# A change to a kernel

A Trainium2 kernel in Tile. Each change is traced through the code before it is run; then its result is given, and at the end why.

## The inputs

From the reference program:

~~~python
kernel_name = 'mk_conv_preact_d2_conv_nchw512_ad2af8'
~~~

The reference program's inputs, by name, type and shape:

~~~text
x: float32 [8, 512, 32, 32]
L0_conv_cv1_w: float32 [512, 512, 1, 1]
L0_conv_cv1_bn: float32 [4, 512]
L0_conv_cv2_w: float32 [512, 1024, 1, 1]
L0_conv_cv2_bn: float32 [4, 512]
L0_conv_m_cv1_w: float32 [2, 256, 256, 3, 3]
L0_conv_m_cv1_bn: float32 [2, 4, 256]
L0_conv_m_qkv_w: float32 [2, 768, 256, 1, 1]
L0_conv_m_rw: float32 [2, 1, 4, 64, 1, 32]
L0_conv_m_rh: float32 [2, 1, 4, 64, 32, 1]
L0_conv_m_cv2_w: float32 [2, 256, 256, 1, 1]
L0_conv_m_cv2_bn: float32 [2, 4, 256]
L1_conv_dw_w: float32 [512, 1, 3, 3]
L1_conv_dw_b: float32 [512]
L1_conv_bn1_g: float32 [512]
L1_conv_bn1_b: float32 [512]
L1_conv_bn1_m: float32 [512]
L1_conv_bn1_v: float32 [512]
L1_conv_pw_w: float32 [512, 512, 1, 1]
L1_conv_pw_b: float32 [512]
L1_conv_bn2_g: float32 [512]
L1_conv_bn2_b: float32 [512]
L1_conv_bn2_m: float32 [512]
L1_conv_bn2_v: float32 [512]
~~~

## The kernel

This version passes the check below. Parts that the changes do not touch are left out, as marked.

~~~python
from contextlib import ExitStack
import numpy as np
import concourse.bass as bass
import concourse.tile as tile
from concourse import mybir
from concourse._compat import with_exitstack
from concourse.masks import make_identity
F32 = mybir.dt.float32
AF = mybir.ActivationFunctionType
ALU = mybir.AluOpType
AX = mybir.AxisListType
P = 128
B, C, F = 8, 512, 32
HW = F * F
KC = C // P
C2 = 256
HEADS, HD = 4, 64
GROUP = 16
NBN = 24
BN0, BN1, BN2, BN3, BN4, BN5 = 0, 4, 8, 12, 16, 20
# ... lines 21 to 27 stand in the diff
    (m, range(a, b), range(2))
    for m, a, b in ((0, 4, 6), (1, 3, 6), (0, 6, 8), (1, 6, 8), (2, 0, 3), (2, 3, 5), (2, 5, 8), (3, 0, 4), (3, 4, 8))
]
LAST_PARTS = [
    (m, range(a, b), range(2))
    for m, a, b in ((0, 0, 6), (1, 0, 2), (0, 6, 8), (1, 2, 5), (1, 5, 7), (1, 7, 8), (2, 0, 3), (2, 3, 5), (2, 5, 8))
# ... lines 34 to 49 stand in the diff
    w s e p w s sc e p s e p w sc w*3 h z n nr*2 Q nr*2 ns z Q sc*2 nc m*2 ma mr ma mr m ma nc m
    ma mr gm mr gd Q gv u A Q x u i A x i gp i*2 Q gb ga*4 Q im id Q iv A Q x ip i*2 ib b bm t*3
# ... lines 52 to 66 stand in the diff
    ns e nc w s h s p w z w e p s e w s p e*2 p sc s w e p*2 w s sc e p w*3 h n nr*4 ns z
"""
TAIL = """
    Q*2 K r2 nc r0 Q r2 sc Q m r0 sc K m*2 ma nc mr ma m r0*2 ma mr r1*2 mr Q*3 ma mr r2 r1*2 u0
    r2 a0 u1 gm a1 gd Q x1 u0 r3 gv x0 gp r3*2 u0 Q r3 gb u0*2 Q u0 a0 i a0 ga Q i x0*2 ga Q i
    u0 a0 i im id ga Q iv ip u1 x0 Q u1*2 ib u1 b a1 x1 bm Q ga u1 t a1 i t Q x1 u1 i*2 a1 t i t
    x1
"""
LAST = """
    Q sc nc*2 m ma m sc m*2 ma rg ma mr*2 ma mr*2 Q*2 A x Q i*2 im id rg iv ip ib b bm Q*2 t A x
# ... lines 77 to 80 left out
class InOrder:
    def __init__(self, tc, engine):
        self.tc, self.engine, self.last = tc, engine, None
    def __getattr__(self, name):
        method = getattr(self.engine, name)
        def call(*args, **kwargs):
            made = method(*args, **kwargs)
            if self.last is not None:
# ... lines 89 to 91 left out
                self.tc.add_manual_dep(made.ins, self.last, how, reason="in_order")
# ... lines 93 to 116 left out
):
    nc = Engines(tc)
    const = ctx.enter_context(tc.tile_pool(name="const", bufs=1))
    workp = ctx.enter_context(tc.tile_pool(name="work", bufs=NWORK))
    ringp = ctx.enter_context(tc.tile_pool(name="ring", bufs=NRING))
    dram = ctx.enter_context(tc.tile_pool(name="dram", bufs=1, space=bass.MemoryType.DRAM))
    small = ctx.enter_context(tc.tile_pool(name="small", bufs=4))
    ps_big = ctx.enter_context(tc.tile_pool(name="ps_big", bufs=2, space=bass.MemoryType.PSUM))
    ps_acc = ctx.enter_context(tc.tile_pool(name="ps_acc", bufs=3, space=bass.MemoryType.PSUM))
    ps_mm = ctx.enter_context(tc.tile_pool(name="ps_mm", bufs=1, space=bass.MemoryType.PSUM))
    def const_tile(shape, name):
        return const.tile(shape, F32, tag=name, name=name)
    def work_tile(name):
        return workp.tile([P, HW], F32, tag="work", name=name)
    def big_tile(name):
        return ps_big.tile([P, 2, 512], F32, tag="big", name=name)
# ... lines 133 to 136 left out
    x_all = const_tile([P, KC, HW], "xt")
    xt = [x_all[:, c, :] for c in range(KC)]
    h_all = const_tile([P, KC, HW], "ht")
    ht = [h_all[:, c, :] for c in range(KC)]
    def load_chunk(dst, b, c):
        nc.sync.dma_start(dst[c], x[b, c * P : (c + 1) * P, :])
    def load(dst, b):
        for c in range(KC):
            load_chunk(dst, b, c)
# ... lines 146 to 149 left out
    nc.scalar.dma_start(v_sb, vecs)
    w1_sb = const_tile([P, KC, C], "w1_sb")
# ... lines 152 to 164 stand in the diff
    s_dram = [
        [
            dram.tile([P, len(q), 4, P], F32, tag=f"s{p}_{i}", name=f"s{p}")
# ... lines 168 to 171 left out
    PRODUCTS = ("a11", "a12", "s2", "s1", "s3", "a22", "s4")
    q_dram = [
        [dram.tile([P, 7, 2, P], F32, tag=f"q{i}_{p}", name=f"q{i}") for p in range(2)]
# ... lines 175 to 180 left out
    def load_raw(l, dy):
        nc.sync.dma_start(raw[l][dy], wm1[:, l, 3 * dy : 3 * dy + 3])
    for l in range(2):
        for dy in range(3):
            load_raw(l, dy)
    r_dram = [dram.tile([P, 2, HW], F32, tag=f"r{l}", name="r") for l in range(2)]
    ones = const_tile([P, 32], "ones")
    nc.gpsimd.memset(ones, 1.0)
    rng = const_tile([P, B * 2 * HEADS], "rng")
    rng_used = [0]
    warm = const_tile([P, 2], "warm")
# ... lines 192 to 202 stand in the diff
        nc.vector.tensor_scalar(sc[:, BN4:], bn[:, 3, BN4:], 1e-5, None, ALU.add)
        nc.gpsimd.tensor_tensor(sc, sc, mhalf, ALU.pow)
        yield
        nc.vector.tensor_tensor(sc, sc, bn[:, 0, :], ALU.mult)
        nc.vector.tensor_tensor(bi, bn[:, 2, :], sc, ALU.mult)
        nc.vector.tensor_tensor(bi, bn[:, 1, :], bi, ALU.subtract)
# ... lines 209 to 215 stand in the diff
    rh = v_sb[:, V_RH : V_RH + 4 * F].rearrange("p (l m h) -> p l m h", l=2, h=F)
    def act(o, i, func, n):
        nc.scalar.activation(o, i, func, bias=bi[:, n : n + 1], scale=sc[:, n : n + 1])
    def img(ap):
        return ap.rearrange("p (h w) -> p h w", w=F)
# ... lines 221 to 233 stand in the diff
    def add(name, *pieces):
        todo.setdefault(name, []).extend(pieces)
    def go(plan, without=()):
        for word in plan.split():
            name, _, n = word.partition("*")
            if name in without:
# ... lines 240 to 246 stand in the diff
        def halves(t):
            return kc2(t[:, : 2 * C2]), kc2(t[:, 2 * C2 :])
        def along_rows(j, dy):
            g = [kc2(raw[l][dy][:, 2 * C2 * t : 2 * C2 * (t + 1)]) for t in range(3)]
            t = planes[j, dy] = work_tile("uplane")
            p, q = halves(t)
            if j == 2:
                nc.scalar.mul(p, g[0], 1.5)
                nc.scalar.mul(q, g[2], 6.0)
                return
            a, _ = halves(work_tile("wtmp"))
            if j == 0:
                tt(a, g[0], g[2], ALU.add)
                tt(p, a, g[1], ALU.add)
                tt(q, a, g[1], ALU.subtract)
            else:
# ... lines 263 to 295 stand in the diff
    ring = []
    def ring_sources():
        for b in range(B):
            for l in range(2):
# ... lines 300 to 306 stand in the diff
                    for m in range(2):
                        yield w2[:, :, m * P : (m + 1) * P], 1024
            if 0 < b < B - 1:
# ... lines 310 to 312 left out
                continue
            for m in range(KC):
# ... lines 315 to 321 stand in the diff
                continue
            if holds and len(sources) <= holds[0]:
                waiting[0] += 1
                continue
            src = sources.pop(0)
            t = ringp.tile([P, 2048], F32, tag="ring", name="wring")
            o = t[:, : src[1]]
            if src[1] == 1024:
                o = o.rearrange("p (k o) -> p k o", o=P)
            nc.sync.dma_start(o, src[0])
# ... lines 332 to 343 left out
    def group_norm(names, src, dst, chunks):
        n = len(chunks)
        mv = small.tile([P, n, 2], F32, tag=f"mv{n}", name="mv", bufs=2)
        gm, rs, nb, d = (
            small.tile([P, n], F32, tag=f"{t}{n}", name=t, bufs=2) for t in ("gm", "rs", "nb", "d")
        )
        st, ps = {}, {}
# ... lines 351 to 376 left out
        work = (
            [lambda i=i, c=c, h=h: stats(i, c, h) for i, c in enumerate(chunks) for h in range(2)],
            [mean_sums],
            [means],
            [deviation_sums],
            [deviations],
# ... lines 383 to 392 left out
    def by_quarters(rights, names, pairs):
        src, sums = rights
# ... lines 395 to 412 left out
    def one_pair(right, kinds, finish):
        banks, kept, w = {}, [], []
# ... lines 415 to 448 left out
    def layer1_front(groups, last=False):
# ... lines 450 to 457 left out
        def tap(c, t):
            dst, src = img(ht[c]), img(norm[c])
            dy, dx = t // 3 - 1, t % 3 - 1
            o = dst[:, max(0, -dy) : F - max(0, dy), max(0, -dx) : F - max(0, dx)]
            i = src[:, max(0, dy) : F - max(0, -dy), max(0, dx) : F - max(0, -dx)]
            nc.vector.scalar_tensor_tensor(o, i, dw[:, c, t : t + 1], o, ALU.mult, ALU.add)
# ... lines 464 to 481 left out
    def layer1_back(b):
        box, banks, keep = {}, {}, {}
        def bank(m, n):
            if (m, n) not in banks:
# ... lines 486 to 488 left out
                elif (m, n) == (2, 1):
                    banks[m, n] = ps_mm.tile([P, 512], F32, tag="mm", name="ps_pw")
# ... lines 491 to 493 left out
        def part(m, n, ks):
# ... lines 495 to 502 left out
        def close(m, n, ps=None):
# ... lines 504 to 519 left out
        if b < B - 1:
            pairs = [lambda ps, low, n, p=p: close(2 * p + low, n, ps) for p in range(2)]
# ... lines 522 to 530 left out
    def cv1(order):
        open_, banks = {}, {}
        def first(m, ks):
            if m not in open_:
                open_[m] = big_tile("ps_cv1")
            for k in ks:
                for n in range(2):
                    nc.tensor.matmul(
                        open_[m][:, n, :],
                        w1_sb[:, k, m * P : (m + 1) * P],
                        pt[k][:, n * 512 : (n + 1) * 512],
                        start=(k == 0),
# ... lines 543 to 549 stand in the diff
                nc.tensor.matmul(
                    banks[m, n],
                    w1_sb[:, k, m * P : (m + 1) * P],
                    pt[k][:, n * 512 : (n + 1) * 512],
                    start=(k == 0),
# ... lines 555 to 655 stand in the diff
                ab = inner_planes[m].rearrange("p (j i n) -> p j i n", j=2, i=2)
                sd = half_sums[m] = work_tile("sd")
                x, y = (
                    sd[:, i * 512 : (i + 1) * 512].rearrange("p (j n) -> p j n", j=2)
                    for i in range(2)
                )
                tt(x, ab[:, :, 0], ab[:, :, 1], ALU.add)
                tt(y, ab[:, :, 0], ab[:, :, 1], ALU.subtract)
                return
            sd, y = half_sums.pop(m), work_tile("y")
# ... lines 666 to 672 left out
        def ends(m):
            pc = outer_planes[m][:, :512]
            e = ys[m].rearrange("p (r n) -> p r n", r=4)[:, 0:4:3]
            tt(e, e, pc.rearrange("p (r n) -> p r n", r=2), ALU.subtract)
        def close(m):
            n = 2 * l + m
            nc.scalar.activation(
                z[:, m, :],
# ... lines 681 to 704 stand in the diff
        wt, tiles, values = [], {}, {}
        def weights():
            if not wt:
                wt.append(ring.pop(0)[:, : 6 * C2].rearrange("p (k o) -> p k o", k=2))
            return wt[0]
        def products(m, k):
            w = weights()
            if m not in tiles:
                tiles[m] = big_tile("ps_qk")
            for n in range(2):
                nc.tensor.matmul(
                    tiles[m][:, n, :],
                    w[:, k, m * P : (m + 1) * P],
                    z[:, k, n * 512 : (n + 1) * 512],
                    start=(k == 0),
# ... lines 720 to 725 stand in the diff
            nc.gpsimd.dma_start(kr[:, m, :], r_dram[l][:, m], accum_op=ALU.add)
# ... lines 727 to 741 stand in the diff
                values[g] = ps_big.tile([P, 4, C2], F32, tag="big", name="ps_v")
# ... lines 743 to 769 left out
    def attention():
        last = HW // P - 1
        steps = [(m, ih, jt) for m in range(2) for ih in range(2) for jt in range(HW // P)]
        pss, es, sm, accs, rs, dns, rr, parts = {}, {}, {}, {}, {}, {}, {}, {}
# ... lines 774 to 810 left out
        def part(m, ih):
            t = parts[m, ih] = work_tile("part")[:, :512]
# ... lines 813 to 829 left out
            wide = rs[m] = work_tile("rw")
# ... lines 831 to 833 left out
        def check(m, src):
            n = rng_used[0]
            rng_used[0] += 1
            src = dns[m] if src == 0 else rr[m][:, :512]
            nc.scalar.activation(rr[m][:, 512:], src, AF.Copy, accum_out=rng[:, n : n + 1])
        def scale(m, ih):
            c = slice(ih * 512, (ih + 1) * 512)
            nc.vector.tensor_tensor(z[:, m, c], z[:, m, c], rs[m][:, c], ALU.mult)
        both = [(m, ih) for m in range(2) for ih in range(2)]
# ... lines 843 to 854 left out
    def cv2m(l):
        banks, ts = {}, {}
        order = [(n, m) for n in range(2) for m in range(2)]
        def products(n, m):
            banks[n, m] = bank_tile("ps_m2")
            for k in range(2):
                nc.tensor.matmul(
                    banks[n, m],
                    wm2_sb[:, l, k, m * P : (m + 1) * P],
                    z[:, k, n * 512 : (n + 1) * 512],
# ... lines 865 to 877 stand in the diff
        open_, begun, ts = {}, dict(partial), {}
# ... lines 879 to 885 stand in the diff
                open_[m] = big_tile("ps_cv2"), ring.pop(0)
            ps, wt = open_[m]
# ... lines 888 to 896 left out
        def keep(m):
            nc.scalar.copy(ht[m], flat(open_.pop(m)[0]))
        def products(m, ks, ns):
            some(m, ks, ns, begun.get(m, 0), 2 * KC - 1)
            if 2 * KC - 1 in ks and ns[-1] == 1:
                ring_load()
        def add_begun(m):
            nc.vector.tensor_tensor(ht[m], flat(open_[m][0]), ht[m], ALU.add)
        def norm(m, q, n):
            if q == 0:
# ... lines 907 to 914 stand in the diff
            if n == 1:
                nc.vector.tensor_tensor(xt[m], ts[m], xt[m], ALU.add)
                return
            to_rows(m, q, ts[m][:, q * 512 : (q + 1) * 512])
        add("Q", *[lambda m=m, n=n: begin(m, n) for m, n in partial])
        add("K", *[lambda m=m: keep(m) for m, n in partial])
        add("Q", *[lambda m=m, ks=ks, ns=ns: products(m, ks, ns) for m, ks, ns in parts])
        add("u", *[lambda m=m: add_begun(m) for m, n in partial])
        last = [(m, 0, 1) for m in range(KC - 1)] + [(KC - 1, q, pieces) for q in range(pieces)]
# ... lines 924 to 931 stand in the diff
        a = {
            f"a{1 + o}{1 + i}": w[:, 4 * i : 4 * i + 4, o * P : (o + 1) * P]
# ... lines 934 to 936 left out
        def store(name):
            i = name not in QUARTERS[0]
            nc.sync.dma_start(s_dram[p][i][:, QUARTERS[i].index(name)], a[name])
# ... lines 940 to 954 left out
    def combine_more(i, src):
        w = h_all[:, 2:, :].rearrange("p a b -> p (a b)").rearrange("p (k o) -> p k o", o=C)
        v = w.rearrange("p k (r low o) -> p k r low o", r=2, low=2)
        tiles = {}
        def part(name, r):
# ... lines 960 to 963 left out
        def store(name):
            for p in range(2):
                r = 1 - p if i == 0 else p
                nc.sync.dma_start(q_dram[i][p][:, PRODUCTS.index(name)], part(name, r))
# ... lines 968 to 971 left out
        def sums(names, how):
            t = work_tile("scomb").rearrange("p (q r k o) -> p q r k o", q=2, r=2, o=P)
            for j, (name, (x, y, op)) in enumerate(zip(names, how)):
                tiles[name] = t[:, j]
                for r in range(2):
                    nc.vector.tensor_tensor(part(name, r), part(x, r), part(y, r), op)
                store(name)
        add(
            "cw",
            load,
            lambda: sums(("s1", "s2"), (("a21", "a22", ALU.add), ("s1", "a11", ALU.subtract))),
            lambda: sums(("s3", "s4"), (("a11", "a21", ALU.subtract), ("a12", "s2", ALU.subtract))),
        )
    def quartered():
# ... lines 986 to 997 stand in the diff
            [part(4 * i + c, n) for c in range(4)] for i in range(2) for n in range(2)
        )
        t1, t2, t3 = (chunks(t.rearrange("p a b -> p (a b)")) for t in (kr, z, vt))
        t4 = []
        def less(o, x, y, c):
            if not o:
                o.extend(chunks(work_tile("t4")) + chunks(work_tile("t4")))
            nc.vector.tensor_tensor(o[c], x[c], y[c], ALU.subtract)
# ... lines 1006 to 1008 left out
        tiles, banks, kept, outs = {}, {}, {}, {}
# ... lines 1010 to 1032 left out
                kept["first"] = work_tile("part2")
# ... lines 1034 to 1044 left out
                outs[m] = work_tile("c2")
# ... lines 1046 to 1087 left out
    for b in range(B):
        first, last = b == 0, b == B - 1
        if first:
# ... lines 1091 to 1100 left out
            def released():
                holds.pop(0)
                n, waiting[0] = waiting[0], 0
# ... lines 1104 to 1147 left out
):
# ... lines 1149 to 1152 left out
    small = ctx.enter_context(tc.tile_pool(name="g_small", bufs=4))
    ps_big = ctx.enter_context(tc.tile_pool(name="gps_big", bufs=2, space=bass.MemoryType.PSUM))
    ps_t = ctx.enter_context(tc.tile_pool(name="gps_t", bufs=2, space=bass.MemoryType.PSUM))
    ps_mm = ctx.enter_context(tc.tile_pool(name="gps_mm", bufs=2, space=bass.MemoryType.PSUM))
    def const_tile(shape, name):
        return const.tile(shape, F32, tag=name, name=name)
    pt = [const_tile([P, HW], f"pt{c}") for c in range(KC)]
    xt = [const_tile([P, HW], f"xt{c}") for c in range(KC)]
# ... lines 1161 to 1184 left out
    y0 = const_tile([P, 2, HW], "y0")
    yp = [const_tile([P, 2, F + 2, F + 2], f"yp{l}") for l in range(2)]
# ... lines 1187 to 1189 left out
    qy = const_tile([P, 2, HW], "qy")
    kr = const_tile([P, 2, HW], "kr")
    vt = const_tile([P, HW // P, C2], "vt")
    at = [const_tile([P, 4, 512], f"at{i}") for i in range(2)]
    bn = v_sb[:, V_BN : V_BN + 4 * NBN].rearrange("p (f n) -> p f n", n=NBN)
    sc = const_tile([P, NBN], "sc")
# ... lines 1196 to 1202 left out
    ab = const_tile([P, 8], "ab")
    nc.vector.tensor_tensor(ab, v_sb[:, V_AB : V_AB + 8], sc[:, BN4:], ALU.mult)
    nc.vector.tensor_tensor(bi[:, BN4:], bi[:, BN4:], ab, ALU.add)
    dw = v_sb[:, V_DW : V_DW + 9 * KC].rearrange("p (c t) -> p c t", t=9)
    rw = v_sb[:, V_RW : V_RW + 4 * F].rearrange("p (l m w) -> p l m w", l=2, w=F)
    rh = v_sb[:, V_RH : V_RH + 4 * F].rearrange("p (l m h) -> p l m h", l=2, h=F)
    def act(o, i, func, n):
        nc.scalar.activation(o, i, func, bias=bi[:, n : n + 1], scale=sc[:, n : n + 1])
    def img(ap):
        return ap.rearrange("p (h w) -> p h w", w=F)
    def flat(ps):
        return ps.rearrange("p n f -> p (n f)")
    def inner(t, m):
        return t[:, m, 1 : F + 1, 1 : F + 1]
    def group_norm(src, dst):
        mv = small.tile([P, KC, 2], F32, tag="mv", name="mv", bufs=2)
        gm = small.tile([P, KC], F32, tag="gm", name="gm", bufs=2)
# ... lines 1220 to 1241 left out
        work = [lambda c=c: stats(c) for c in range(KC)]
# ... lines 1243 to 1246 left out
        work = group_norm(xt, pt)
# ... lines 1248 to 1251 left out
            def tap(t, c=c, src=src, dst=dst):
                dy, dx = t // 3 - 1, t % 3 - 1
                o = dst[:, max(0, -dy) : F - max(0, dy), max(0, -dx) : F - max(0, dx)]
                i = src[:, max(0, dy) : F - max(0, -dy), max(0, dx) : F - max(0, -dx)]
                nc.vector.scalar_tensor_tensor(o, i, dw[:, c, t : t + 1], o, ALU.mult, ALU.add)
# ... lines 1257 to 1303 left out
        src = yp[l]
# ... lines 1305 to 1358 left out
        work = list(work)
# ... lines 1360 to 1467 left out
def conv_stack_kernel(tc, *args):
    nc = tc.nc
    with tc.tile_pool(name="flagp", bufs=1) as flagp:
# ... lines 1471 to 1530 left out
~~~

## The check

Each version is built for the chip and then run in the instruction-level simulator with its race detector on. The run must end, and the outputs must be finite and agree with the reference within bounds. A version can fail by a data race, a semaphore race, a deadlock, NaN or inf, wrong values, a read of memory that it has not written, or a refusal by the build. The simulator fills memory that was never written with NaN and refuses most reads of bytes that still belong to an earlier tile. Tile gives a tile its slot at its first write; tiles of one tag take their slots in the order in which the code first writes them, while other ready work may be reordered; a deadlock over slots is found when the kernel is built.

## Change 1, to the kernel above

~~~diff
--- before.py
+++ after.py
@@ -21,7 +21,7 @@
 V_BN, V_AB, V_DW, V_RW, V_RH = 0, 96, 104, 140, 268
 V_N = 396
 LIMIT = 1e20
-PITCH = F // 4 + 1
+ROWS = F // 4 * (F // 4 + 1)
 NWORK = 11
 NRING = 5
 FIRST_PARTS = [
@@ -34,16 +34,13 @@
 ] + [(3, range(4), (0,)), (3, range(4, 8), (0,)), (3, range(8), (1,))]
 PREPARATION = ("dp", "g", "gm", "gd", "gv", "gp", "gb", "ga")
 FIRST = """
-    g*6 gm gd gv g gp g gb gm gd ga gv ga c gp fo gb c ta0 ga ta0 ga ta0 ti0 fo ta2 to0*2 c
-    ti0*2 ca ta2*2 c rl ca ta1*3 ti2 ti1 to1 d ti1 d y ya to1 ti1 y ya ti2 to2 d y ti2 d to2 rl
-    ya y d*2 ya d P Rc R P d*3 Rc R d*2 P Rc R B P Rc R B*2 P*2 Rc R E Ez B Rc R E Ez k*2 X k dw
-    ta0 ka k kp ka ta0*2 v kp ti0 v va ti0 v ti0 q v va ta1 q ta1 qa q*2 qa ta1 s e s e p to0 s
-    e p w to0 s e w*2 ti1 s e p ti1*2 p s e p w s to1 s e p w e p w s w to1 ta2 e s e w h p z
-    ta2 s e p ta2 s ti2 e w*2 s e w ti2 to2 ti2 s e w s e to2 w s e w s e w s e rh p w p*5 h z
+    g*6 gm gd gv g gp g gb gm gd ga gv ga c gp fo gb c ta0 ga ta0 ga ta0 ti0*2 fo ti0 ta2 c ti0*3 ca to0*2 ta2*2 c rl ca ti2*6 ta1 to2 dr*2 ta1*2 dr*2 to2 ti1 y dr*2 ti1 dr*2 ya ti1 dr*2 ti1 dr*2 ti1*2 to1 dr*2 y ya to1 dr*2 d*3 rl y ya P Rc P Rc*2 d R*2 P Rc d R*2 d y ya P Rc P Rc*2 d R*2 P Rc d R*2 d P Rc P Rc*2 B*2 R*2 P Rc E B*2 Ez R*2 E Ez k*2 X k dw
+    ta0 ka k kp ka ta0*2 v kp ti0*2 v va ti0*2 v ti0*2 q v va ta1 q ta1 qa q*2 qa ta1 s e s e p to0 s
+    e p w to0 s e w*2 ti1*2 s e p ti1*4 p s e p w s to1 s e p w e p w s w to1 ta2 e s e w h p z
+    ta2 s e p ta2 s ti2*2 e w*2 s e w ti2*4 to2 s e w s e to2 w s e w s e w s e rh p w p*5 h z
     s*2 w e*2 n s e w p s p w nr e p w nr*2 s e nc s nr e ns p w s e p w*2 nc s e p w h z s e s
     w s*2 p*2 e w p e*2 p sc p w sc s w e p w s e p w*3 h z n nr*4 ns nc sc Q K m ma sc dp mr
-    m*2 ma mr m ma mr ma mr d*4 Q nc K d*3 P d P Rc R d*2 Rc R d*2 P Rc R P*2 Rc B R B P Rc R E
-    Ez Rc B*2 R E Ez k X dx k*3 ka*2 kp*2 v*2 q v*2 va*2 cw*3 rk cw q*2 qa q qa s*2 e*2 p s e p
+    m*2 ma mr m ma mr ma mr dr*8 Q dr*8 nc K d*3 P Rc P Rc*2 d R*2 P Rc d R*2 d P Rc P Rc*2 d R*2 P Rc d R*2 d P Rc P Rc*2 B*2 R*2 P Rc E B*2 Ez R*2 E Ez k X dx k*3 ka*2 kp*2 v*2 q v*2 va*2 cw*3 rk cw q*2 qa q qa s*2 e*2 p s e p
     w s e w s p cw*2 e s e w s e p rk p w s e p*2 s e w s e g*2 w*2 p w h z s e w cw s e p*2
     cw*2 rk s e w*2 s e w s*2 p e rk w p s e g w p g p s*2 e g w g e*2 p w h z p s w e g p w n
     nr s e nr p w g s e s p w nr e s e w p w*2 s nr p e s e w h ns p s e p nc*2 s w e p w s e p
@@ -52,15 +49,13 @@
     Q A t x i*2
 """
 HEAD = """
-    t c*2 t b im id bm c ca iv t ip t l t*2 ib lr b t*3 c bm ca b y d y bm d ya d*2 ya d*3 y P d
-    Rc R d*2 P Rc R d ya P d Rc R B P Rc R P B*2 Rc R E P Ez Rc B R E Ez y k*3 ya k ka X lp ka
+    t c*2 t b im id bm c ca iv t ip t l t*2 ib lr b t*3 c bm ca dr*8 b y dr*4 y bm dr*4 ya d*3 ya P Rc P Rc*2 d R*2 P Rc d R*2 d y P Rc P Rc*2 d R*2 P ya Rc d R*2 d P Rc P Rc*2 B*2 R*2 P Rc E B*2 Ez R*2 E Ez y k*3 ya k ka X lp ka
     kd*2 t*5 v*2 l t va v*2 va t lr q*2 t*2 lp t q qa s q e qa s e p s t e w t s e w l s*2 p*2 w
     e*2 p w s p e s w t s w t e s e p lr e p w*2 h z s e p w s t w s p s e p e*2 w*2 p s e w s t
     e p s w p s e w e t p*2 w lp t h z s*2 e*2 w s*2 n e p*2 e w*2 s nr s p e w nr e p s e w nr
     s nr t p ns l w e p*2 w lr lp w ot h s e s w p ot w s w s e*2 p*2 e w p s e w s e ot p*2 z
     sc w nc w*2 h n nc o O nr ok Ok z nr*2 sc nr ns o ou oa O*2 Ou sc Oa m sc nc m*2 ma*2 m ma
-    mr ot mr ma mr o nc mr ou d Ou o O d ou Ou o d O ou*2 oa Ou*2 d Oa o O P d*2 Rc d*3 R P d*2
-    Rc R d P Rc P R B Rc P B Rc P R B*2 Rc R ou E oa Ou R Oa o O dp E Ez*2 X k v k v ou oa Ou
+    mr ot mr ma mr o nc mr ou dr*4 Ou o O dr*4 ou Ou o dr*4 O ou*2 oa Ou*2 dr*4 Oa o O d*3 P Rc P Rc*2 d R*2 P Rc d R*2 d P Rc P Rc*2 d R*2 P Rc d R*2 d P Rc P Rc*2 B*2 R*2 ou oa Ou Oa P Rc E B*2 Ez R*2 o O dp E Ez X k v k v ou oa Ou
     fr*2 Oa ka kd f*2 fr*2 f*2 dx va k v*2 k va q*4 ka kd qa*2 s*3 e*2 p e w p s e w s*2 e*2 p*3
     w s*2 g e*2 w*2 s p e w*2 s e w p s*2 h g e g p w s w z p e*2 s w e g*2 s*2 w*2 p e*2 g p*3
     g s w*2 e p s e w h s*2 e*2 p z p w*2 s p e p s n nr*3 w e s g e p w p s w*3 e p s nc e nr s
@@ -152,13 +147,13 @@
     nc.sync.dma_start(w1_sb, w1)
     wm2_sb = const_tile([P, 2, 2, C2], "wm2_sb")
     y0 = const_tile([P, 2, HW], "y0")
-    yp = [const_tile([P, 4, 2, F, PITCH], f"yp{l}") for l in range(2)]
+    yp = [const_tile([P, 2, 4, 4, ROWS], f"yp{l}") for l in range(2)]
     z = const_tile([P, 2, HW], "z")
     qy = const_tile([P, 2, HW], "qy")
     kr = const_tile([P, 2, HW], "kr")
     vt = const_tile([P, HW // P, C2], "vt")
     u_dram = [
-        [dram.tile([P, 2, 4, 2, P], F32, tag=f"u{l}_{i}", name=f"u{l}") for i in range(6)]
+        [dram.tile([P, 4, 2, 2, P], F32, tag=f"u{l}_{i}", name=f"u{l}") for i in range(9)]
         for l in range(2)
     ]
     QUARTERS = (("a11", "s1", "a12"), ("s2", "s3", "a22", "s4"))
@@ -192,11 +187,12 @@
     nc.gpsimd.memset(warm, 0.0)
     mhalf = const_tile([P, NBN], "mhalf")
     nc.gpsimd.memset(mhalf, -0.5)
+    vrows = const_tile([P, 6, 8, HD], "vrows")
     for t in yp:
         nc.gpsimd.memset(t, 0.0)
     sc = const_tile([P, NBN], "sc")
     bi = const_tile([P, NBN], "bi")
-    sc12 = const_tile([P, 4], "sc12")
+    sc36 = const_tile([P, 4], "sc36")
     def fold_norms():
         bn = v_sb[:, V_BN : V_BN + 4 * NBN].rearrange("p (f n) -> p f n", n=NBN)
         nc.vector.tensor_scalar(sc[:, :BN4], bn[:, 3, :BN4], 1e-3, None, ALU.add)
@@ -209,7 +205,7 @@
         ab = const_tile([P, 8], "ab")
         nc.vector.tensor_tensor(ab, v_sb[:, V_AB : V_AB + 8], sc[:, BN4:], ALU.mult)
         nc.vector.tensor_tensor(bi[:, BN4:], bi[:, BN4:], ab, ALU.add)
-        nc.vector.tensor_scalar(sc12, sc[:, BN2 : BN2 + 4], -1.0 / 12.0, None, ALU.mult)
+        nc.vector.tensor_scalar(sc36, sc[:, BN2 : BN2 + 4], 1.0 / 36.0, None, ALU.mult)
         yield
     dw = v_sb[:, V_DW : V_DW + 9 * KC].rearrange("p (c t) -> p c t", t=9)
     rw = v_sb[:, V_RW : V_RW + 4 * F].rearrange("p (l m w) -> p l m w", l=2, w=F)
@@ -221,13 +217,15 @@
     def flat(ps):
         return ps.rearrange("p n f -> p (n f)")
     def by_phase(ap):
-        return ap.rearrange("p (h t r) -> p r h t", t=F // 4, r=4)
+        return ap.rearrange("p (i q t r) -> p r q i t", q=4, t=F // 4, r=4)
     def phases(ap):
-        return ap.rearrange("p (r h t) -> p r h t", h=F, t=F // 4)
-    def rows(ap):
-        return ap.rearrange("p (q t) -> p q t", t=F // 4)
-    def inner(t, m):
-        return t[:, :, m, :, : F // 4]
+        return ap.rearrange("p (r q i t) -> p r q i t", q=4, i=F // 4, t=F // 4)
+    def half_of(l, m, n):
+        if l == 0:
+            t = yp[0][:, m, :, 2 * n : 2 * n + 2, F // 4 :]
+        else:
+            t = yp[1][:, n].rearrange("p q (r k) x -> p q r k x", k=2)[:, :, :, m, F // 4 :]
+        return t.rearrange("p q r x -> p r q x")
     def kc2(ap):
         return ap.rearrange("p (m c) -> p m c", m=2)
     todo = {}
@@ -240,7 +238,7 @@
                 continue
             for _ in range(int(n or 1)):
                 todo[name].pop(0)()
-    PAIRS = ((1, 2), (3, 4), (0, 5))
+    UNITS = [(0, k) for k in (1, 3, 2, 4, 0, 5)] + [(1, k) for k in (0, 5, 1, 3, 2, 4)]
     def transform_weights(l, outer_queue):
         tt, stt = nc.vector.tensor_tensor, nc.vector.scalar_tensor_tensor
         planes = {}
@@ -263,33 +261,45 @@
                 stt(a, g[2], 4.0, g[0], ALU.mult, ALU.add)
                 stt(p, g[1], 2.0, a, ALU.mult, ALU.add)
                 stt(q, g[1], -2.0, a, ALU.mult, ALU.add)
-        def store(j, c, t, queue=nc.sync):
+        def store(j, k, t, queue=nc.sync):
             for m in range(2):
+                n = UNITS.index((m, k))
                 src = t.rearrange("p (i m x) -> p i m x", i=2, m=2)[:, :, m]
-                dst = u_dram[l][2 * j + m][:, :, c].rearrange("p i k o -> p i (k o)")
+                dst = u_dram[l][3 * j + n // 4][:, n % 4].rearrange("p i k o -> p i (k o)")
                 queue.dma_start(dst, src)
         box = {}
         def inner_rows(j, step):
-            if step == 0:
+            first, mid, last = (planes[j, dy] for dy in range(3))
+            if step in (0, 3):
                 t = box[j] = work_tile("ucomp")
-                tt(t, planes[j, 0], planes[j, 2], ALU.add)
-            elif step == 1:
+                if step == 0:
+                    tt(t, first, last, ALU.add)
+                else:
+                    stt(t, last, 4.0, first, ALU.mult, ALU.add)
+            elif step in (1, 4):
                 u = work_tile("ucomp")
-                tt(u, box[j], planes[j, 1], ALU.add)
-                store(j, 1, u)
+                if step == 1:
+                    tt(u, box[j], mid, ALU.add)
+                else:
+                    stt(u, mid, 2.0, box[j], ALU.mult, ALU.add)
+                store(j, step // 3 * 2 + 1, u)
             else:
                 t = box.pop(j)
-                tt(t, t, planes.pop((j, 1)), ALU.subtract)
-                store(j, 2, t)
-        def outer_rows(j, c, dy):
+                if step == 2:
+                    tt(t, t, mid, ALU.subtract)
+                else:
+                    stt(t, mid, -2.0, t, ALU.mult, ALU.add)
+                    planes.pop((j, 1))
+                store(j, step // 3 * 2 + 2, t)
+        def outer_rows(j, k, dy):
             t = planes.pop((j, dy))
-            nc.scalar.mul(t, t, 2.0)
-            store(j, c, t, outer_queue)
+            nc.scalar.mul(t, t, 1.5 if k == 0 else 6.0)
+            store(j, k, t, outer_queue)
         return (
             [[lambda j=j, dy=dy: along_rows(j, dy) for dy in range(3)] for j in range(3)],
-            [[lambda j=j, i=i: inner_rows(j, i) for i in range(3)] for j in range(3)],
+            [[lambda j=j, i=i: inner_rows(j, i) for i in range(6)] for j in range(3)],
             [
-                [lambda j=j, c=c, dy=dy: outer_rows(j, c, dy) for c, dy in ((0, 0), (3, 2))]
+                [lambda j=j, k=k, dy=dy: outer_rows(j, k, dy) for k, dy in ((0, 0), (5, 2))]
                 for j in range(3)
             ],
         )
@@ -300,7 +310,7 @@
                 if b and l:
                     for p in range(2):
                         yield q_dram[1][p].rearrange("p q k o -> p (q k o)"), 1792
-                for i in range(6):
+                for i in range(9):
                     yield u_dram[l][i].rearrange("p a b c d -> p (a b c d)"), 2048
                 yield wqkv[:, l].rearrange("p k o -> p (k o)"), 1536
                 if b == l == 0:
@@ -315,7 +325,7 @@
                 yield w2[:, :, m * P : (m + 1) * P], 1024
         yield wpw.rearrange("p k o -> p (k o)"), 2048
     sources = list(ring_sources())
-    holds, waiting = [len(sources) - 9], [0]
+    holds, waiting = [len(sources) - 12], [0]
     def ring_load(n=1):
         for _ in range(n):
             if not sources:
@@ -543,7 +553,8 @@
                         stop=(k == KC - 1),
                     )
         def first_end(m):
-            act(inner(yp[0], m - 2), by_phase(flat(open_.pop(m))), AF.Silu, BN0 + m)
+            out = yp[0][:, m - 2, :, :, F // 4 :].rearrange("p q r (i t) -> p r q i t", t=F // 4)
+            act(out, by_phase(flat(open_.pop(m))), AF.Silu, BN0 + m)
         def half(m, n):
             banks[m, n] = bank_tile("ps_y0")
             for k in range(KC):
@@ -555,101 +566,159 @@
                     stop=(k == KC - 1),
                 )
         def half_end(m, n):
-            dst = phases(y0[:, m, :])[:, :, n * 16 : n * 16 + 16]
+            dst = phases(y0[:, m, :])[:, :, :, n * 4 : n * 4 + 4]
             act(dst, by_phase(banks.pop((m, n))), AF.Silu, BN0 + m)
         add("c", *[lambda m=m, ks=ks: first(m, ks) for m, ks in order])
         add("ca", *[lambda m=m: first_end(m) for m in (2, 3)])
         add("y", *[lambda m=m, n=n: half(m, n) for m in range(2) for n in range(2)])
         add("ya", *[lambda m=m, n=n: half_end(m, n) for m in range(2) for n in range(2)])
     def conv3(l):
-        yf = yp[l].rearrange("p r k h t -> p (r k h t)")
         tt, stt = nc.vector.tensor_tensor, nc.vector.scalar_tensor_tensor
         n8 = F // 4
-        def tap(r, off):
-            n = 2 * F * PITCH
-            a = yf[:, r * n + off : (r + 1) * n + off]
-            return a.rearrange("p (q t) -> p q t", t=PITCH)[:, :, :n8]
-        d = [tap(3, -1), tap(0, 0), tap(1, 0), tap(2, 0), tap(3, 0), tap(0, 1)]
-        temps, pairs, banks, corner = {}, {}, {}, {}
         comps = [t.rearrange("p a b -> p (a b)") for t in (kr, vt, qy)]
-        def component(j, c):
-            return comps[j][:, c * 512 : (c + 1) * 512]
+        temps, banks, copies = {}, {}, {}
+        slot = {5: 0, 0: 1, 1: 2, 2: 3, 3: 4, 4: 5}
+        slots = vrows if l else vrows.rearrange("p s (r k) x -> p s r k x", k=2)
+        def like(t, o):
+            return t.rearrange("p (g x) -> p g x", x=HD) if len(o.shape) == 3 else t
+        def by_rows(n, step):
+            y = yp[l][:, n]
+            if l == 0:
+                o = [slots[:, slot[k], :, n] for k in range(6)]
+                both = slots[:, :2, :, n]
+            else:
+                o = [flat(vrows[:, slot[k], 4 * n : 4 * n + 4]) for k in range(6)]
+                both = vrows[:, :2, 4 * n : 4 * n + 4]
+            if step == 0:
+                temps["ab"] = work_tile("vtmp")[:, :512]
+                temps["four"] = work_tile("vtmp")
+            ab, four = temps["ab"], temps["four"]
+            own = y[:, :, :, n8:].rearrange("p q g x -> p (q g) x")
+            low, high = own[:, :8], own[:, 8:]
+            a, b = (like(ab[:, i * 256 : (i + 1) * 256], o[0]) for i in range(2))
+            d = [like(four[:, i * 256 : (i + 1) * 256], o[0]) for i in range(4)]
+            parts = four.rearrange("p (s x) -> p s x", s=4)
+            if step == 0:
+                stt(ab.rearrange("p (g x) -> p g x", x=HD), low, -4.0, high, ALU.mult, ALU.add)
+            elif step == 1:
+                tt(o[1], b, a, ALU.add)
+            elif step == 2:
+                tt(o[2], b, a, ALU.subtract)
+            elif step == 3:
+                out = parts[:, 0:4:2].rearrange("p s (g x) -> p s g x", x=HD)
+                tt(out, y[:, 2:, :, n8:], y[:, :2, :, n8:], ALU.subtract)
+            elif step == 4:
+                near, far = (
+                    bass.AP(
+                        y.tensor,
+                        y.offset + at,
+                        [y.ap[0], [4 * ROWS - n8, 2], [ROWS, 4], [1, HD]],
+                    )
+                    for at in (2 * n8, 8 * ROWS + n8)
+                )
+                out = parts[:, 1:4:2].rearrange("p s (g x) -> p s g x", x=HD)
+                tt(out, near, far, ALU.subtract)
+            elif step == 5:
+                stt(o[3], d[0], 2.0, d[2], ALU.mult, ALU.add)
+            elif step == 6:
+                stt(o[4], d[0], -2.0, d[2], ALU.mult, ALU.add)
+            else:
+                i0, i1 = (
+                    i.rearrange("p s (g x) -> p s g x", x=HD) for i in (parts[:, 0:4:3], parts[:, 1:3])
+                )
+                stt(both, i0, -4.0, i1, ALU.mult, ALU.add)
+        n6 = 6 * P
+        taps = vrows.rearrange("p s (r k) x -> p r s (k x)", r=4)
+        zf = z.rearrange("p a b -> p (a b)")[:, : 2 * n6]
+        low, high = (zf.rearrange("p (s r x) -> p r s x", r=2, x=P)[:, i] for i in range(2))
+        def edge(t, i):
+            return t.rearrange("p (q t) -> p q t", t=n8)[:, :, i]
         def along_rows(j, step):
-            if step == 0:
-                t = work_tile("vtmp")
-                a, b = temps[j] = rows(t[:, :512]), rows(t[:, 512:])
+            p, q = (
+                comps[j][:, i * n6 : (i + 1) * n6].rearrange("p (s x) -> p s x", x=P)
+                for i in range(2)
+            )
+            if step == 0 and j < 2:
+                v = vrows.rearrange("p s (h g) x -> p h s (g x)", h=2)
+                out = zf.rearrange("p (s x) -> p s x", s=6)
                 if j == 0:
-                    stt(a, d[2], -4.0, d[4], ALU.mult, ALU.add)
-                    stt(b, d[1], -4.0, d[3], ALU.mult, ALU.add)
-                elif j == 1:
-                    tt(a, d[4], d[2], ALU.subtract)
-                    tt(b, d[3], d[1], ALU.subtract)
+                    stt(out, v[:, 0], -4.0, v[:, 1], ALU.mult, ALU.add)
                 else:
-                    tt(a, d[0], d[2], ALU.subtract)
-                    tt(b, d[5], d[3], ALU.subtract)
-                return
-            pairs[j] = work_tile("v")
-            p, q = rows(pairs[j][:, :512]), rows(pairs[j][:, 512:])
-            a, b = temps[j]
-            if j == 0:
-                tt(p, a, b, ALU.add)
-                tt(q, a, b, ALU.subtract)
+                    tt(out, v[:, 1], v[:, 0], ALU.subtract)
+            elif step == 0:
+                v = vrows.rearrange("p s (r k) (i t) -> p r s (k i) t", r=4, t=n8)
+                for name, at in (("a", 0), ("b", n8 - 1)):
+                    t = temps[name] = work_tile("v")[:, :n6]
+                    o = t.rearrange("p (s q t) -> p s q t", s=6, t=n8)
+                    if name == "a":
+                        tt(o[:, :, :, 1:], v[:, 1, :, :, 1:], v[:, 3, :, :, : n8 - 1], ALU.subtract)
+                        nc.scalar.copy(o[:, :, :, 0], v[:, 1, :, :, 0])
+                    else:
+                        tt(o[:, :, :, : n8 - 1], v[:, 0, :, :, 1:], v[:, 2, :, :, : n8 - 1], ALU.subtract)
+                        nc.scalar.mul(o[:, :, :, n8 - 1], v[:, 2, :, :, n8 - 1], -1.0)
+            elif j == 0:
+                tt(p if step == 1 else q, high, low, ALU.add if step == 1 else ALU.subtract)
             elif j == 1:
-                stt(p, b, 2.0, a, ALU.mult, ALU.add)
-                stt(q, b, -2.0, a, ALU.mult, ALU.add)
+                s = 2.0 if step == 1 else -2.0
+                stt(p if step == 1 else q, low, s, high, ALU.mult, ALU.add)
             else:
-                c, e = temps[1]
-                stt(p, a, 4.0, c, ALU.mult, ALU.add)
-                stt(q, e, -4.0, b, ALU.mult, ALU.add)
-        def across_rows(j, step):
-            x = pairs[j].rearrange("p (q i y t) -> p q i y t", q=4, y=2, t=n8)
-            o = [component(j, c).rearrange("p (q i t) -> p q i t", q=4, t=n8) for c in range(4)]
-            last = F // 2 - 1
-            if step == 0:
-                tt(o[1], x[:, :, :, 0], x[:, :, :, 1], ALU.add)
-                tt(o[2], x[:, :, :, 1], x[:, :, :, 0], ALU.subtract)
-            else:
-                tt(o[0][:, :, 1:], x[:, :, :last, 1], x[:, :, 1:, 1], ALU.subtract)
-                nc.scalar.mul(o[0][:, :, 0], x[:, :, 0, 1], -1.0)
-                tt(o[3][:, :, :last], x[:, :, :last, 0], x[:, :, 1:, 0], ALU.subtract)
-                nc.scalar.copy(o[3][:, :, last], x[:, :, last, 0])
-        place = {1: 0, 0: 1, 2: 2, 3: 3}
-        def products(j, m):
-            ps = banks[j, m] = big_tile("ps_c3")
-            u = ring.pop(0).rearrange("p (i c k o) -> p i c k o", i=2, c=4, k=2)
-            for c in (1, 2, 0, 3):
+                t = temps["a" if step == 1 else "b"].rearrange("p (s x) -> p s x", x=P)
+                if step == 1:
+                    stt(p, t, -4.0, high, ALU.mult, ALU.add)
+                else:
+                    stt(q, low, -4.0, t, ALU.mult, ALU.add)
+        place = {1: 0, 3: 1, 2: 2, 4: 3, 0: 4, 5: 5}
+        def products(j, part):
+            u = ring.pop(0).rearrange("p (x i k o) -> p x i k o", x=4, i=2, k=2)
+            for x in range(4):
+                m, row = UNITS[4 * part + x]
+                if (j, m) not in banks:
+                    banks[j, m] = big_tile("ps_c3")
+                ps = flat(banks[j, m])
                 for i in range(2):
-                    at = place[c] * 256 + i * P
+                    at = place[row] * P + i * HD
                     for k in range(2):
+                        from_ = ((i * 6 + slot[row]) * 2 + k) * HD
                         for o in (0, HD):
                             nc.tensor.matmul(
-                                flat(ps)[o : o + HD, at : at + P],
-                                u[:, i, c, k, o : o + HD],
-                                component(j, c)[:, (2 * i + k) * P : (2 * i + k + 1) * P],
+                                ps[o : o + HD, at : at + HD],
+                                u[:, x, i, k, o : o + HD],
+                                comps[j][:, from_ : from_ + HD],
                                 start=(k == 0),
                                 stop=(k == 1),
                             )
             ring_load()
         inner_planes, outer_planes, ys = {}, {}, {}
+        def rows_copy(j, m, part):
+            if (j, m) not in copies:
+                copies[j, m] = work_tile("c1")
+            c = slice(0, 512) if part == 0 else slice(512, 768)
+            nc.scalar.copy(copies[j, m][:, c], flat(banks[j, m])[:, c])
         def rows_back(j, m, step):
-            ps = flat(banks[j, m])
-            ms = [rows(ps[:, place[c] * 256 : (place[c] + 1) * 256]) for c in range(4)]
             if step == 0:
-                corner[j, m] = rows(work_tile("c1")[:, :256])
-                nc.scalar.copy(corner[j, m], ms[1])
+                temps["sd"] = work_tile("c2")
+                if j == 0:
+                    inner_planes[m] = work_tile("mid")
+                if j == 2:
+                    outer_planes[m] = work_tile("mid")
+            c, sd = copies[j, m], temps["sd"]
+            if step == 0:
+                tt(sd[:, :256], c[:, :256], c[:, 256:512], ALU.add)
+                tt(sd[:, 256:512], c[:, :256], c[:, 256:512], ALU.subtract)
                 return
-            c1 = corner.pop((j, m))
-            if j == 0:
-                inner_planes[m] = work_tile("mid")
-            if j == 2:
-                outer_planes[m] = work_tile("mid")
             dst = outer_planes[m][:, :512] if j == 2 else inner_planes[m][:, j * 512 : j * 512 + 512]
-            o = dst.rearrange("p (q y t) -> p q y t", y=2, t=n8)
-            even, odd = o[:, :, 0], o[:, :, 1]
-            tt(even, ms[2], c1, ALU.add)
-            tt(odd, c1, ms[2], ALU.subtract)
-            tt(even, ms[0], even, ALU.add)
-            tt(odd, odd, ms[3], ALU.subtract)
+            o = dst.rearrange("p (q y x) -> p q y x", q=2, x=HD)
+            s1, s2, d1, d2 = (
+                sd[:, i * P : (i + 1) * P].rearrange("p (q x) -> p q x", x=HD) for i in range(4)
+            )
+            stt(o[:, :, 0], s2, -0.25, s1, ALU.mult, ALU.add)
+            stt(o[:, :, 3], d2, -2.0, d1, ALU.mult, ALU.add)
+            stt(o[:, :, 1], d2, -0.5, d1, ALU.mult, ALU.add)
+            tt(o[:, :, 2], s1, s2, ALU.subtract)
+            e = o[:, :, 0:4:3]
+            outer = c[:, 512:768].rearrange("p (y q x) -> p q y x", y=2, q=2)
+            tt(e, e, outer, ALU.subtract)
+            copies.pop((j, m))
         half_sums = {}
         def along_back(m, step):
             if step == 0:
@@ -681,24 +750,24 @@
                 ys[m],
                 AF.Silu,
                 bias=bi[:, BN2 + n : BN2 + n + 1],
-                scale=sc12[:, n : n + 1],
+                scale=sc36[:, n : n + 1],
             )
         jm = [(j, m) for j in range(3) for m in range(2)]
-        for j in range(3):
-            add("d", *[lambda j=j, i=i: along_rows(j, i) for i in range(2)])
-            add("d", *[lambda j=j, i=i: across_rows(j, i) for i in range(2)])
-        add("P", *[lambda j=j, m=m: products(j, m) for j, m in jm])
-        add("Rc", *[lambda j=j, m=m: rows_back(j, m, 0) for j, m in jm])
-        add("R", *[lambda j=j, m=m: rows_back(j, m, 1) for j, m in jm])
+        add("dr", *[lambda n=n, i=i: by_rows(n, i) for n in range(2) for i in range(8)])
+        add("d", *[lambda j=j, i=i: along_rows(j, i) for j in range(3) for i in range(3)])
+        add("P", *[lambda j=j, i=i: products(j, i) for j in range(3) for i in range(3)])
+        parts = ((0, 0), (0, 1), (1, 1), (1, 0))
+        add("Rc", *[lambda j=j, m=m, i=i: rows_copy(j, m, i) for j in range(3) for m, i in parts])
+        add("R", *[lambda j=j, m=m, i=i: rows_back(j, m, i) for j, m in jm for i in range(2)])
         add("B", *[lambda m=m, i=i: along_back(m, i) for m in range(2) for i in range(2)])
         add("E", *[lambda m=m: ends(m) for m in range(2)])
         add("Ez", *[lambda m=m: close(m) for m in range(2)])
         add("X", lambda: nc.scalar.activation(warm[:, 1:], warm[:, :1], AF.Exp))
     def positions(l, m):
         t = work_tile("pos")
-        full = [P, 4, F, F // 4]
-        col = rw[:, l, m, :].rearrange("p (t r) -> p r t", r=4).unsqueeze(2)
-        row = rh[:, l, m, :].unsqueeze(1).unsqueeze(3)
+        full = [P, 4, 4, F // 4, F // 4]
+        col = rw[:, l, m, :].rearrange("p (t r) -> p r t", r=4).unsqueeze(2).unsqueeze(2)
+        row = rh[:, l, m, :].rearrange("p (i q) -> p q i", q=4).unsqueeze(1).unsqueeze(4)
         nc.vector.tensor_tensor(phases(t), col.to_broadcast(full), row.to_broadcast(full), ALU.add)
         nc.sync.dma_start(r_dram[l][:, m], t)
     def qkv(l, by_input):
@@ -720,6 +789,9 @@
                     stop=(k == 1),
                 )
         full = [P, 4, F, F // 4]
+        part = [P, 4, F // 4, F // 4]
+        def by_column(ap):
+            return ap.rearrange("p (r h t) -> p r h t", h=F, t=F // 4)
         def keys(m):
             nc.scalar.copy(kr[:, m, :], flat(tiles.pop(m + 2)))
         def add_positions(m):
@@ -727,15 +799,16 @@
         def columns(m):
             col = rw[:, l, m, :].rearrange("p (t r) -> p r t", r=4)
             nc.vector.tensor_tensor(
-                phases(kr[:, m, :]),
-                phases(flat(tiles.pop(m + 2))),
+                by_column(kr[:, m, :]),
+                by_column(flat(tiles.pop(m + 2))),
                 col.unsqueeze(2).to_broadcast(full),
                 ALU.add,
             )
         def lines(m):
-            row = rh[:, l, m, :].unsqueeze(1).unsqueeze(3)
-            kk = phases(kr[:, m, :])
-            nc.gpsimd.tensor_tensor(kk, kk, row.to_broadcast(full), ALU.add)
+            row = rh[:, l, m, :].rearrange("p (i q) -> p q i", q=4).unsqueeze(3)
+            for r in range(4):
+                kk = phases(kr[:, m, :])[:, r]
+                nc.gpsimd.tensor_tensor(kk, kk, row.to_broadcast(part), ALU.add)
         def value_products(g, js):
             w = weights()
             if g not in values:
@@ -865,13 +938,14 @@
                     start=(k == 0),
                     stop=(k == 1),
                 )
+        def by_rq(ap):
+            return ap.rearrange("p (r q x) -> p r q x", r=2, q=4)
         def norm(n, m):
             ts[n, m] = work_tile("m2")[:, :512]
             act(ts[n, m], banks.pop((n, m)), AF.Silu, BN3 + 2 * l + m)
         def residual(n, m):
-            r = slice(2 * n, 2 * n + 2)
-            dst = inner(yp[1], m) if l == 0 else phases(qy[:, m, :])
-            nc.vector.tensor_tensor(dst[:, r], phases(ts[n, m]), inner(yp[l], m)[:, r], ALU.add)
+            dst = half_of(1, m, n) if l == 0 else by_rq(qy[:, m, n * 512 : (n + 1) * 512])
+            nc.vector.tensor_tensor(dst, by_rq(ts[n, m]), half_of(l, m, n), ALU.add)
         for name, piece in (("m", products), ("ma", norm), ("mr", residual)):
             add(name, *[lambda n=n, m=m, piece=piece: piece(n, m) for n, m in order])
     def last_conv(parts, partial=(), pieces=1):
@@ -879,7 +953,7 @@
         def rhs(k, n):
             i, m = k // 2, k % 2
             if i in (1, 2):
-                return yp[i - 1][:, 2 * n : 2 * n + 2, m, :, : F // 4]
+                return half_of(i - 1, m, n)
             return (y0 if i == 0 else qy)[:, m, n * 512 : (n + 1) * 512]
         def some(m, ks, ns, start, stop):
             if m not in open_:
@@ -907,8 +981,9 @@
                 ts[m] = work_tile("c2")
             src, t = ht[m] if m in begun else flat(open_[m][0]), ts[m]
             if n == 1:
-                i = src.rearrange("p (r h t) -> p h t r", h=F, t=F // 4)
-                act(t.rearrange("p (h t r) -> p h t r", t=F // 4, r=4), i, AF.Silu, BN1 + m)
+                i = src.rearrange("p (r q i t) -> p i q t r", q=4, i=F // 4, t=F // 4)
+                o = t.rearrange("p (i q t r) -> p i q t r", q=4, t=F // 4, r=4)
+                act(o, i, AF.Silu, BN1 + m)
             else:
                 act(t[:, q * 512 : (q + 1) * 512], src[:, q * 512 : (q + 1) * 512], AF.Silu, BN1 + m)
         def residual(m, q, n):
@@ -924,8 +999,9 @@
         add("A", *[lambda m=m, q=q, n=n: norm(m, q, n) for m, q, n in last])
         add("x", *[lambda m=m, q=q, n=n: residual(m, q, n) for m, q, n in last])
     def to_rows(m, n, t):
-        o = xt[m].rearrange("p (h t r) -> p h t r", t=F // 4, r=4)[:, :, :, 2 * n : 2 * n + 2]
-        i = t.rearrange("p (r h t) -> p h t r", h=F, t=F // 4)
+        o = xt[m].rearrange("p (i q t r) -> p i q t r", q=4, t=F // 4, r=4)
+        o = o[:, :, :, :, 2 * n : 2 * n + 2]
+        i = t.rearrange("p (r q i t) -> p i q t r", q=4, i=F // 4, t=F // 4)
         nc.vector.tensor_tensor(o, i, o, ALU.add)
     def combine_weights(p):
         w = h_all[:, 2:, :].rearrange("p a b -> p (a b)").rearrange("p (k o) -> p k o", o=2 * P)
@@ -986,12 +1062,12 @@
         def part(i, n):
             j, m = i // 2, i % 2
             if j in (1, 2):
-                return yp[j - 1][:, 2 * n : 2 * n + 2, m, :, : F // 4]
+                return half_of(j - 1, m, n)
             t = (y0 if j == 0 else qy)[:, m, n * 512 : (n + 1) * 512]
-            return t.rearrange("p (r h t) -> p r h t", r=2, t=F // 4)
+            return t.rearrange("p (r q x) -> p r q x", r=2, q=4)
         def chunks(t):
             return [
-                t[:, i * 512 : (i + 1) * 512].rearrange("p (r h t) -> p r h t", r=2, t=F // 4)
+                t[:, i * 512 : (i + 1) * 512].rearrange("p (r q x) -> p r q x", r=2, q=4)
                 for i in range(t.shape[1] // 512)
             ]
         b11, b12, b21, b22 = (
~~~

### Trace

1. Hunks in order.
 - `PITCH` becomes `ROWS = 8*9 = 72`.
 - The FIRST and HEAD plans are rewritten with `dr` words and more `P`, `Rc`, `R`.
 - `yp` becomes [P,2,4,4,72] and `u_dram` grows from 6 to 9 tiles per layer.
 - `vrows` [P,6,8,64] is added, and `sc12` becomes `sc36`.
 - `by_phase` and `phases` gain a q axis; `half_of` replaces `inner`.
 - `UNITS`, `store`, `inner_rows` and `outer_rows` are rewritten.
 - The ring yields 9 weight tiles per layer, and `holds` goes from 9 to 12.
 - `first_end`, `half_end` and most of `conv3` change.
 - `positions`, `columns`, `lines`, `residual`, `rhs`, `norm`, `to_rows`, `part` and `chunks` follow the new layout.

2. Space. `yp` was 4*2*32*9 = 2304 floats and is now 2*4*4*72 = 2304, unchanged. `vrows` adds 3072 floats, 12288 bytes per partition. Several allocations (`pt` among them) stand in left-out lines, so no total can be formed.

3. Row weights. `inner_rows` gives row 1 = g0+g2+g1, row 2 = g0+g2-g1, row 3 = g0+4g2+2g1, row 4 = g0+4g2-2g1. `outer_rows` gives row 0 = 1.5*g0 and row 5 = 6*g2. These are the four-output, three-tap weights times 6, with rows 1 and 2 negated and rows 3 and 4 multiplied by 4 more. Times -6, the outputs should be
 y0 = (m1+m2) - 0.25(m3+m4) - m0,
 y1 = (m1-m2) - 0.5(m3-m4),
 y2 = (m1+m2) - (m3+m4),
 y3 = (m1-m2) - 2(m3-m4) - m5.
 Along and across together the factor is 36, which `sc36` removes with 1/36.

4. Does `by_rows` make matching inputs? With image row 4i+q, the window is d0 = previous q3, d1..d4 = q0..q3, d5 = next q0.
 - Step 0: a = d3-4d1, b = d4-4d2. Steps 1 and 2 give a+b and b-a, right for rows 1 and 2.
 - Step 3: parts 0 and 2 are d3-d1 and d4-d2.
 - Step 4: `near` starts at 16, so q0 shifted by one block of 8; its second entry is 16+280 = 296 = 288+8, q1. `far` starts at 584, q2; its second entry is 864, q3 shifted back through its pad. So part 1 = d5-d3 and part 3 = d2-d0.
 - Step 7 makes slot 0 = -4(d3-d1)+(d5-d3), row 5, and slot 1 = -4(d2-d0)+(d4-d2), row 0.
 `slot = {5: 0, 0: 1, ...}` agrees. The shifted reads run only into pads zeroed by `nc.gpsimd.memset(t, 0.0)`.

5. Does every bank get written before its copy? `products` part 0 handles UNITS (0,1),(0,3),(0,2),(0,4); part 1 (0,0),(0,5),(1,0),(1,5); part 2 the inner rows of m=1. Places 0..3 fill columns 0..511, the first bank; places 4 and 5 fill 512..767, the second. `Rc` runs (0,0),(0,1),(1,1),(1,0), and the plan `P Rc P Rc*2 d R*2 P Rc d R*2` copies each part after its products. The two `o` halves of a bank are open at once but write different quadrants (partitions 0-63 and 64-127), and within each half a k pair starts and stops before the next group, so a later start clears no open group. The two live `big` tiles match `bufs=2`.

6. Index extents: `from_` reaches ((6+5)*2+1)*64+64 = 1536, the 2*768 that `along_rows` writes into each `comps[j]`. The scratch `zf` takes 1536 of z's 2048. Both fit.

7. Plan counts: FIRST's opening line holds `dr*2` eight times, 16 in all, equal to 2 halves times 8 steps. `y` and `ya` feed `y0`, not `yp`, so their interleaving does no harm.

8. `rows_back` step 0. Columns are row1, row3, row2, row4, each 128 wide. `c[:, :256] + c[:, 256:512]` gives s1 = m1+m2, s2 = m3+m4; the difference gives d1 and d2. Step 1's four assignments match the sums of step 3. The destination is `"p (q y x) -> p q y x"` with q=2, y=4, and q is the plane index i, because `at = place[row] * P + i * HD`. `along_back` agrees: it splits each 512 as `i=2`, n=256.

9. The outer rows: are they subtracted from the right outputs? `e = o[:, :, 0:4:3]` has axes [P, q, y, x], y in {0, 3}. `outer = c[:, 512:768].rearrange("p (y q x) -> p y q x", y=2, q=2)` has axes [P, y, q, x]. Both are [P,2,2,64], so no shape check objects. `tt(e, e, outer, ALU.subtract)` pairs by position:
 - e[q0,y0] gets row 0, plane 0: right.
 - e[q0,y3] gets row 0, plane 1: it needs row 5, plane 0.
 - e[q1,y0] gets row 5, plane 0: it needs row 0, plane 1.
 - e[q1,y3] gets row 5, plane 1: right.
 Half of the corrected entries receive another plane's value. Could a later line undo this? `along_back` mixes planes by fixed sums, and `ends` applies only `outer_planes`, itself made the same way. Nothing swaps the two back. This runs for every j, m, layer and image.

10. Operand ranks. `positions` now gives a vector `tensor_tensor` four free axes, [4,4,8,8], whose `row` steps are 0, 1, 4, 0 and cannot merge; `to_rows` has a similar input. The Trainium skill, on DVE scalar operands, describes the `s3s3d3_tt` layout as three 3-D patterns, and `lines` splits its own loop over r. Whether the builder refuses the four-axis form, or lowers it otherwise, no printed line shows. This stays a possible refusal.

11. Ring: 9 yields per layer match nine `products` calls, each popping one tile of 4*2*2*128 = 2048. The `holds` change from 9 to 12 matches three more tiles for layer 1 of the first image. Work-slot lifetimes (`copies`, `sd`, `mid`) are short within each `R*2`; the full slot order depends on left-out lines.

12. Weighing. The axis swap in `tt(e, e, outer, ALU.subtract)` is certain on every schedule, finite, and large: outputs y0 of one plane and y3 of the other take the wrong term in both 3x3 convolutions. A build refusal over four-axis vector operands would come earlier but rests on unseen builder behaviour; a space or slot failure is less likely still. The forecast is a run that ends with finite but wrong outputs.

Verdict before the run: it gives wrong values (chance of passing: 4 in 100).

### Result

The version deadlocked.

~~~text
DeadlockException: Deadlock detected!
Tile v_4021 (needed by I-4023, InstActivation from kernel.py::82) is waiting for a slot of tag 'work' of pool 'work' (bufs=11); all of that tag's slots are held by c1_3978, c1_4016, kept_3700, kept_3702, mid_3889, mid_3934, pw_3716, pw_3726, pw_3793, pw_3801, v_4018.
Tile wring_4110 (needed by I-4111, InstDMACopy from kernel.py::82) is waiting for a slot of tag 'ring' of pool 'ring' (bufs=5); all of that tag's slots are held by wring_3009, wring_3056, wring_3976, wring_4013, wring_4064.
If the tiles on a line above must be live at the same time, raise bufs= for their tag or give some of them another tag.
  line 1603, in kernel: with tile.TileContext(nc) as tc:
~~~

## Why change 1 failed

Another version passed the same check. Against the failing version (the hunks that bear on the fault; 6 others are left out):

~~~diff
--- before.py
+++ after.py
@@ -647,26 +648,21 @@
                     tt(out, v[:, 1], v[:, 0], ALU.subtract)
             elif step == 0:
                 v = vrows.rearrange("p s (r k) (i t) -> p r s (k i) t", r=4, t=n8)
-                for name, at in (("a", 0), ("b", n8 - 1)):
-                    t = temps[name] = work_tile("v")[:, :n6]
-                    o = t.rearrange("p (s q t) -> p s q t", s=6, t=n8)
-                    if name == "a":
-                        tt(o[:, :, :, 1:], v[:, 1, :, :, 1:], v[:, 3, :, :, : n8 - 1], ALU.subtract)
-                        nc.scalar.copy(o[:, :, :, 0], v[:, 1, :, :, 0])
-                    else:
-                        tt(o[:, :, :, : n8 - 1], v[:, 0, :, :, 1:], v[:, 2, :, :, : n8 - 1], ALU.subtract)
-                        nc.scalar.mul(o[:, :, :, n8 - 1], v[:, 2, :, :, n8 - 1], -1.0)
+                a, b = (t.rearrange("p s (q t) -> p s q t", t=n8) for t in (p, q))
+                e = n8 - 1
+                tt(a[:, :, :, 1:], v[:, 1, :, :, 1:], v[:, 3, :, :, :e], ALU.subtract)
+                nc.scalar.copy(a[:, :, :, 0], v[:, 1, :, :, 0])
+                tt(b[:, :, :, :e], v[:, 0, :, :, 1:], v[:, 2, :, :, :e], ALU.subtract)
+                nc.scalar.mul(b[:, :, :, e], v[:, 2, :, :, e], -1.0)
             elif j == 0:
                 tt(p if step == 1 else q, high, low, ALU.add if step == 1 else ALU.subtract)
             elif j == 1:
                 s = 2.0 if step == 1 else -2.0
                 stt(p if step == 1 else q, low, s, high, ALU.mult, ALU.add)
+            elif step == 1:
+                stt(p, p, -4.0, high, ALU.mult, ALU.add)
             else:
-                t = temps["a" if step == 1 else "b"].rearrange("p (s x) -> p s x", x=P)
-                if step == 1:
-                    stt(p, t, -4.0, high, ALU.mult, ALU.add)
-                else:
-                    stt(q, low, -4.0, t, ALU.mult, ALU.add)
+                stt(q, low, -4.0, q, ALU.mult, ALU.add)
         place = {1: 0, 3: 1, 2: 2, 4: 3, 0: 4, 5: 5}
         def products(j, part):
             u = ring.pop(0).rearrange("p (x i k o) -> p x i k o", x=4, i=2, k=2)
@@ -700,7 +696,7 @@
                 if j == 0:
                     inner_planes[m] = work_tile("mid")
                 if j == 2:
-                    outer_planes[m] = work_tile("mid")
+                    outer_planes[m] = copies[j, m]
             c, sd = copies[j, m], temps["sd"]
             if step == 0:
                 tt(sd[:, :256], c[:, :256], c[:, 256:512], ALU.add)
~~~

The fault is slot demand on tag `work` (`bufs=11`) at `along_rows(2, 0)`, which takes two tiles: `for name, at in (("a", 0), ("b", n8 - 1))` with `work_tile("v")`.

The ids fit the plan fragment `P Rc P Rc*2 d R*2`. The second `Rc` of `Rc*2` opens m=1's `c1` (c1_4016, before its own R). The following `d` takes v_4018, then v_4021, whose `nc.scalar.mul` is likely I-4023.

Live at that point are four `pw`, two `kept`, two `mid` (the inner planes), two `c1` and v_4018: 11 in all. v_4021 is the twelfth.

c1_3978 is freed only by the following `R*2`, which first takes another tile, `temps["sd"] = work_tile("c2")`. Tiles of one tag are first written in code order (a rule the check states), so that tile cannot pass v_4021, and the wait is circular. The waiting ring tile is likely a consequence, since the later products stall.

The repair cures this by computing a and b inside `p` and `q`, in `comps[j]`, with no `work` tile. It also sets `outer_planes[m] = copies[j, m]`. In the printed plan `B*2` stands before the first j=2 `R*2`, so with six still held, one inner plane, one `y`, two `c1`, `sd` and an outer `mid` would be 12 there; without the `mid` they are 11 (not run separately).

On a chip. The build stops while the instructions are being ordered, so no program exists and nothing reaches a chip.

The trace in hindsight. Step 11 went wrong. It called the lifetimes of `copies`, `sd`, `mid` "short within each `R*2`" and never listed the `v` tiles. Step 5 had already printed the order (0,0),(0,1),(1,1),(1,0), which opens the second `c1` before the first is consumed. The plan puts `d` between `Rc*2` and `R*2`, and the two `v` tiles last until steps 1 and 2 of j=2. So conv3 alone holds six slots there, and seven with `sd`. In HEAD one run of words, `ou oa Ou Oa`, comes only after the later `B*2 R*2`, a printed warning that other tiles could stay live throughout.

Step 9 is false through a misquotation. The code reads `"p (y q x) -> p q y x"`, which gives the same axes as `e`. No planes are swapped, and no printed hunk of the passing version changes that line. Step 12 rests its forecast on that swap and ranks a slot failure among the least likely, so it falls with step 9. Step 11 also misplaces the three extra held tiles: the first 12 sources are nine `u_dram[0]` tiles, `wqkv[:, 0]` and two `w2` pieces, so the change of `holds` from 9 to 12 follows layer 0 of the first image (l = 0), not layer 1.

Step 10's four-axis operands remain unproved, since the build stopped elsewhere. How the passing version forms them is not shown in the hunks printed here.

To carry over. When a rewritten plan or piece adds tiles to a shared tag, count the live tiles at each word, from each tile's first write to its last access, including those that other pieces hold across that word. Then check that the word which frees a slot is not behind the tile that needs one.
